# A change to a kernel

A Trainium2 kernel in raw Bass. Each change is traced through the code before it is run; then its result is given, and at the end why.

## The inputs

From the reference program:

~~~python
kernel_name = 'mk_adj_preln_d2_adj_r2_83f32d'
~~~

The reference program's inputs, by name, type and shape:

~~~text
x: float32 [2048, 512]
adj: float32 [2048, 2048]
L0_gnn_adj_scaling_factor: float32 []
L0_gnn_weight: float32 [512, 512]
L0_gnn_wgt_alpha: float32 []
L0_gnn_act_alpha: float32 []
L0_gnn_act_alpha2: float32 []
L1_gnn_rel_pair_index: int32 [10000, 2]
L1_gnn_Wq: float32 [512, 512]
L1_gnn_bq: float32 [512]
L1_gnn_Wk: float32 [512, 512]
L1_gnn_bk: float32 [512]
~~~

## The kernel

This version passes the check below. Parts that the changes do not touch are left out, as marked.

~~~python
from contextlib import ExitStack
import concourse.bass as bass
from concourse import mybir
ALU = mybir.AluOpType
ACT = mybir.ActivationFunctionType
AX_X = mybir.AxisListType.X
F32 = mybir.dt.float32
F32R = mybir.dt.float32r
BF16 = mybir.dt.bfloat16
F16 = mybir.dt.float16
U8 = mybir.dt.uint8
I16 = mybir.dt.int16
I32 = mybir.dt.int32
P = 128
# ... lines 15 to 17 left out
BELOW_ONE = 1.0 - 2.0**-24
S_SCALE, S_WA, S_AA, S_AA2 = range(4)
# ... lines 20 to 26 stand in the diff
    GT = 4
    G = T // GT
    CHUNK = T * P
    PIECE = CHUNK // 4
    NE = pairs.shape[0]
# ... lines 32 to 35 left out
    EARLY = 2
    TURN = 6
# ... lines 38 to 46 stand in the diff
            return ctx.enter_context(nc.sbuf_tensor(name, shape, dt))
        def ps(name, shape, dt):
            return ctx.enter_context(nc.psum_tensor(name, shape, dt))
        def align(at):
            return (at + 31) // 32 * 32
        def over(name, shape, dt, at):
            return nc.alloc_sbuf_tensor_at(name, shape, dt, offset=at)
        def sem(name):
            return ctx.enter_context(nc.semaphore(name))
        x_sb = sb("x_sb", [P, T, D], F32)
# ... lines 57 to 82 stand in the diff
        w_half = sb("w_half", [P, 2], F32)
        w_mv = sb("w_mv", [P, 2], F32)
        w_sm = sb("w_sm", [P, 8], F32)
        xs = sb("xs", [P, EARLY, 2], F32)
        xm = sb("xm", [P, EARLY], F32)
        st = sb("st", [P, T + 1, 6], F32)
        mv = sb("mv", [P, T, 2], F32)
        ve = sb("ve", [P, T], F32)
        minus_half = sb("minus_half", [P, T], F32)
        rs = sb("rs", [P, T], F32)
        nm = sb("nm", [P, T], F32)
        nb = sb("nb", [P, T], F32)
# ... lines 95 to 100 stand in the diff
        wqT_sb = over("wqT_sb", [P, KD, D], F32, parts_at + 4 * row)
        wkT_sb = over("wkT_sb", [P, KD, D], F32, parts_at + 5 * row)
        on_diag = over("on_diag", [P, N], F32, parts_at + 4 * row)
        attn_T = over("attn_T", [P, N], F32, parts_at + 5 * row)
        h2 = over("h2", [P, T, D], F32, raw_at + 3 * row)
        iota = over("iota", [P, N], mybir.dt.int16, w_i_at)
# ... lines 107 to 111 left out
        pair_at = over("pair_at", [P, EC], I32, parts_at + row)
        row_id = sb("row_id", [P, 1], F32)
        soft = sb("soft", [P, 4], F32)
        h_stage, q_stage, hT_stage, out_stage = (ring[:, b, :] for b in range(RING))
# ... lines 116 to 121 stand in the diff
        FIRST = len(first_ln)
        x_loads = [(0, 1), (1, 1), (2, 2)] + [(g * GT, GT) for g in range(1, G)]
# ... lines 124 to 130 stand in the diff
        w_sum = sem("w_sum")
        w_tot = sem("w_tot")
# ... lines 133 to 145 left out
        var_ready = sem("var_ready")
        nm_ready = sem("nm_ready")
        last_var = sem("last_var")
        r_ready = sem("r_ready")
# ... lines 150 to 156 left out
        hqT_bounded = sem("hqT_bounded")
        sup_in_psum = sem("sup_in_psum")
        z_ready = sem("z_ready")
        sup_ready = sem("sup_ready")
        sup_h_ready = sem("sup_h_ready")
# ... lines 162 to 166 left out
        screened = sem("screened")
        chunk_used = sem("chunk_used")
        acc_done = sem("acc_done")
        x1_ready = sem("x1_ready")
# ... lines 171 to 224 left out
        def wait_lo_piece(eng, p):
            if p == 0:
                eng.wait_ge(lo_by_pool, 1)
            else:
                eng.wait_ge(lo_piece, p)
        def wait_hi(eng, k):
            if k <= GT:
                eng.wait_ge(hi_piece, 4 * (k + 1))
            else:
                eng.wait_ge(hi_ready, k - GT)
        def wait_lo(eng, k):
            if k <= GT:
                wait_lo_piece(eng, 4 * k + 3)
                if k == 0:
# ... lines 239 to 255 stand in the diff
            return eng.If(eng.value_load(flag[0:1, 0:1]) > 0)
        def one_ahead(eng, *sems):
            for s, step in sems:
                eng.sem_inc(s, step)
        @block.sync
        def _(sp):
# ... lines 262 to 265 left out
            def load_w(k):
                sp.dma_start(w_sb[:, k, :], weight[k * P:(k + 1) * P, :]).then_inc(w_in[k], 16)
            def load_adj(k):
# ... lines 269 to 275 stand in the diff
                else:
                    sp.wait_ge(last_out_ready, 2)
                cols = slice(0, D) if t < T - 1 else halves[1]
                sp.dma_start(out[t * P:(t + 1) * P, cols], ring[:, t % RING, cols]).then_inc(out_stored[t % RING], 16)
# ... lines 280 to 283 left out
            load_adj(0)
            load_x(3)
            load_adj(1)
# ... lines 287 to 292 stand in the diff
                    wait_hT(sp, j - 2)
# ... lines 294 to 313 stand in the diff
                with sp.Fori(0, T) as t:
                    sp.wait_ge(g_x1, t + 1)
                    sp.dma_start(raw[:, 2, :], adj_u[bass.ds(t * P, P), :]).then_inc(g_adj_in, 16)
                sp.dma_start(wqT_sb[:, :, :], wq_t.rearrange("(k p) o -> p k o", p=P)).then_inc(g_weights_in, 16)
                sp.dma_start(wkT_sb[:, :, :], wk_t.rearrange("(k p) o -> p k o", p=P)).then_inc(g_weights_in, 16)
                sp.dma_start(bias_q[:, :], bq).then_inc(g_weights_in, 16)
                sp.dma_start(bias_k[:, :], bk).then_inc(g_weights_in, 16)
                sp.dma_start(pair_sb[0:EP, :, :], pairs.rearrange("(p c) s -> p c s", p=EP)).then_inc(g_pairs_in, 16)
                sp.wait_ge(g_zeroed, 1)
# ... lines 323 to 333 left out
        def _(act):
            def split_piece(p):
# ... lines 336 to 339 left out
                cols = slice(q * PIECE, (q + 1) * PIECE)
                nc.scalar.activation(hi[:, k % PARTS, cols], raw[:, k % RAW, cols], ACT.Copy,
                                     accum_out=low[:, p:p + 1]).then_inc(hi_piece, 1)
            def split_hi(k):
                act.wait_ge(adj_in[k % RAW], 16 * (k // RAW + 1))
                wait_part_free(act, k)
                at = 4 * (GT + 1) + k - GT - 1
                nc.scalar.activation(hi[:, k % PARTS, :], raw[:, k % RAW, :], ACT.Copy,
                                     accum_out=low[:, at:at + 1]).then_inc(hi_ready, 1)
            def screen_ones(k):
                act.wait_ge(adj_in[k % RAW], 16 * (k // RAW + 1))
                if k:
                    act.wait_ge(screened, k)
                nc.scalar.activation(junk[:, :], raw[:, k % RAW, :], ACT.Relu, bias=below[:, :],
                                     accum_out=screen[:, k:k + 1]).then_inc(screened, 1)
# ... lines 355 to 361 left out
            def round_h(j):
                act.wait_ge(nb_ready, first_no(j) - EARLY)
                if SLOTS <= j < SLOTS + TURN:
                    act.wait_ge(hqT_in_psum, j - SLOTS + 1)
                elif j >= SLOTS + TURN:
                    act.wait_ge(h_turned[j % 2], 16 * ((j - SLOTS - TURN) // 2 + 1))
                nc.scalar.activation(h_i[:, j % SLOTS, :], x_sb[:, j, :], ACT.Identity, bias=nb[:, j:j + 1],
                                     scale=rs[:, j:j + 1]).then_inc(h_ready, 1)
            def relu_sup(j):
                act.wait_ge(sup_in_psum, j + 1)
                if j >= 2:
# ... lines 373 to 380 stand in the diff
                                     bias=nm[:, t:t + 1]).then_inc(yp_ready, 1)
# ... lines 382 to 384 left out
            def sums(t):
# ... lines 386 to 388 left out
                nc.scalar.activation(early_junk, x_sb[:, t, :], ACT.Copy, accum_out=xs[:, t, 0:1]).then_inc(x_summed, 1)
# ... lines 390 to 407 left out
            split_piece(2)
# ... lines 409 to 414 stand in the diff
                for t in (j + 1, j + 2):
# ... lines 416 to 419 left out
                elif j <= T:
                    split_piece(2 * j - T + 2)
# ... lines 422 to 445 stand in the diff
                one_ahead(act, (g_qk_ready, 1))
# ... lines 447 to 467 left out
        def _(pool):
# ... lines 469 to 471 left out
            nc.gpsimd.affine_select(out=ident[:, :], in_=ident[:, :], compare_op=ALU.not_equal, fill=1.0,
                                    base=0, pattern=[[-1, P]], channel_multiplier=1).then_inc(const_ready, 1)
            nc.gpsimd.memset(below[:, :], -BELOW_ONE).then_inc(const_ready, 1)
            nc.gpsimd.memset(minus_half[:, :], -0.5).then_inc(half_ready, 1)
            def centre(n, a, m):
                pool.wait_ge(var_ready, n - EARLY)
                nc.gpsimd.tensor_scalar(nm[:, a:a + m], mv[:, a:a + m, 0], -1.0, None, ALU.mult).then_inc(nm_ready, 1)
# ... lines 479 to 488 left out
            def inverse_root(a, m):
                nc.gpsimd.tensor_tensor(rs[:, a:a + m], ve[:, a:a + m], minus_half[:, 0:m], ALU.pow).then_inc(r_ready, 1)
# ... lines 491 to 494 left out
            def lo_of_piece(p):
                pool.wait_ge(hi_piece, p + 1)
                cols = slice(p * PIECE, (p + 1) * PIECE)
# ... lines 498 to 509 left out
            nc.gpsimd.tensor_scalar(cc(C_W), cc(C_RWA), WGT_LEVELS, None, ALU.mult).then_inc(consts_ready, 1)
            pool.wait_ge(const_part, 2)
            nc.gpsimd.tensor_tensor(cc(C_SUP), cc(C_SUP0), cc(C_RAA2), ALU.mult).then_inc(consts_ready, 1)
            mean_of_sum(1)
            pool.wait_ge(w_var, 1)
            nc.gpsimd.tensor_tensor(ws(W_ROOT), ws(W_VAR), minus_half[:, 0:1], ALU.pow).then_inc(w_root, 1)
            var_of_squares(1)
            inverse_root(1, 1)
            lo_of_piece(0)
            for n in range(EARLY + 1, FIRST + 1):
                a, m = first_ln[n - 1]
                centre(n, a, m)
                inverse_root(a, m)
# ... lines 523 to 536 stand in the diff
                pool.wait_ge(first_stored, 1)
                pool.wait_ge(g_var, 1)
                nc.gpsimd.tensor_tensor(rs[:, :], ve[:, :], minus_half[:, :], ALU.pow).then_inc(g_root, 1)
                nc.gpsimd.memset(raw[:, 0, :], 0.0).then_inc(g_zeroed, 1)
                nc.gpsimd.iota(iota[:, :], pattern=[[1, N]], base=0, channel_multiplier=0,
                               allow_small_or_imprecise_dtypes=True).then_inc(g_iota, 1)
                nc.gpsimd.memset(ident32[:, :], 0.0).then_inc(g_iota, 1)
                nc.gpsimd.iota(row_id[:, :], pattern=[[0, 1]], base=-P, channel_multiplier=1,
                               allow_small_or_imprecise_dtypes=True).then_inc(g_iota, 1)
                pool.wait_ge(g_iota, 3)
                nc.gpsimd.affine_select(out=ident32[:, :], in_=ident32[:, :], compare_op=ALU.not_equal, fill=1.0,
                                        base=0, pattern=[[-1, P]], channel_multiplier=1).then_inc(g_iota, 1)
# ... lines 549 to 560 left out
        def general_vector(dve):
# ... lines 562 to 597 left out
            with dve.Fori(0, T) as t:
                done = [0]
                def chain(ins):
                    done[0] += 1
                    ins.then_inc(g_chain, 1)
                    dve.wait_ge(g_chain, t * STEPS + done[0])
# ... lines 604 to 616 left out
                for h in range(HEADS):
                    dve.wait_ge(g_scores, t * HEADS + (h + 2))
                    for b in range(KD):
                        ins = nc.vector.scalar_tensor_tensor(raw[:, 2, b * D:(b + 1) * D], acc[4 * (h % 2) + b][:, :],
# ... lines 621 to 630 left out
                    else:
                        ins = nc.vector.scalar_tensor_tensor(attn, raw[:, 2, :], soft[:, 3:4], attn, ALU.mult, ALU.add)
# ... lines 633 to 641 left out
        def _(dve):
# ... lines 643 to 647 left out
            def chain(ins):
                dve.wait_ge(dve_chain, step(ins))
# ... lines 650 to 663 left out
            def mean_var(after, a, m):
                dve.wait_ge(dve_chain, after)
                for t in range(a, a + m):
                    ins = nc.vector.bn_aggr(mv[:, t, :], st[:, t, :])
# ... lines 668 to 673 stand in the diff
                nc.vector.tensor_scalar(ve[:, a:a + m], mv[:, a:a + m, 1], EPS, cc(C_IQ2), ALU.add,
                                        ALU.mult).then_inc(var_ready, 1)
            def normalise(n, last):
                variance_in_steps(mean_var(step(last), *first_ln[n - 1]), *first_ln[n - 1])
            def quantise_h(j):
                dve.wait_ge(relu_ready, j + 1)
                dve.wait_ge(r_ready, first_no(j))
                nc.vector.tensor_scalar(h_i[:, j % SLOTS, :], ring[:, j % RING, :], rs[:, j:j + 1], ACT_LEVELS, ALU.mult,
                                        ALU.min).then_inc(hq_ready, 1)
            def bound_hT(j):
# ... lines 684 to 691 left out
                nc.vector.tensor_scalar(h_qT[:, j % 2, :], turned, 0.0, ACT_LEVELS, ALU.max, ALU.min).then_inc(hqT_bounded, 1)
            def quantise_sup(i):
                dve.wait_ge(z_ready, i + 1)
                nc.vector.tensor_scalar(sup_h[:, i, :], z_sup[:, i % 2, :], ACT_LEVELS, None, ALU.min).then_inc(sup_h_ready, 1)
                nc.vector.tensor_scalar(sup[:, i, :], z_sup[:, i % 2, :], ACT_LEVELS, None, ALU.min).then_inc(sup_ready, 1)
            def lo_of_piece(p):
                k, q = p // 4, p % 4
                dve.wait_ge(hi_piece, p + 1)
# ... lines 700 to 712 stand in the diff
                n = FIRST + len(second_ln)
                dve.wait_ge(out_stored[t % RING], 16 * (t // RING))
                relu_at = step(nc.vector.tensor_scalar(ring[:, t % RING, :], x_sb[:, t, :], mv[:, t, 0:1], 0.0,
                                                       ALU.subtract, ALU.max))
                dve.wait_ge(r_ready, n)
                dve.wait_ge(dve_chain, relu_at)
                for cols in halves:
                    nc.vector.scalar_tensor_tensor(ring[:, t % RING, cols], ring[:, t % RING, cols], rs[:, t:t + 1], x_sb[:, t, cols],
                                                   ALU.mult, ALU.add).then_inc(last_out_ready, 1)
# ... lines 722 to 724 left out
            def round_w(k):
                nc.vector.tensor_scalar(w_i[:, k, :], w_sb[:, k, 0:D], ws(W_MEAN), ws(W_SCALE), ALU.subtract,
                                        ALU.mult).then_inc(dve_chain, 1)
                done[0] += 1
                return done[0]
# ... lines 730 to 735 stand in the diff
            nc.vector.bn_aggr(w_half[:, :], w_st[:, 0:KD // 2, :].rearrange("p k s -> p (k s)")).then_inc(w_sum, 1)
# ... lines 737 to 805 left out
            normalise(first_no(13), stats(13))
# ... lines 807 to 830 stand in the diff
                sources = ([(t, acc[t % 8], slice(0, D)) for t in range(a, a + m)] if s < T else
                           [(a, bank, cols) for bank, cols in last_halves])
                for n, (t, bank, cols) in enumerate(sources):
                    dve.wait_ge(acc_done, a + n + 1)
                    nc.vector.scalar_tensor_tensor(x_sb[:, t, cols], bank[:, cols], cc(C_OUT), x_sb[:, t, cols],
                                                   ALU.mult, ALU.add).then_inc(x1_ready, 1)
                    if s == T:
                        dve.wait_ge(x1_ready, a + n + 1)
# ... lines 839 to 843 left out
                if s < T:
                    for t in range(a, a + m):
                        dve.wait_ge(x1_ready, t + 1)
                        ins = stats(t)
                    variance(mean_var(step(ins), a, m), a, m)
                else:
                    dve.wait_ge(dve_chain, step(ins))
                    nc.vector.bn_aggr(mv[:, a, :], st[:, a:a + 2, :].rearrange("p h s -> p (h s)")).then_inc(last_var, 1)
                    dve.wait_ge(last_var, 1)
# ... lines 853 to 866 stand in the diff
                if s + 1 == T:
                    dve.wait_ge(flag_sum, 1)
                    nc.vector.tensor_copy(flag[:, :], acc[0][:, 0:1]).then_inc(flag_ready, 1)
# ... lines 870 to 872 left out
        def _(pe):
# ... lines 874 to 895 left out
            def aggregate_first(j, rows=range(GT)):
# ... lines 897 to 902 left out
                pe.wait_ge(sup_ready, j + 1)
                wait_lo_piece(pe, j)
                for t in rows:
                    at = (j % GT) * GT + t
                    ins = nc.tensor.matmul(acc[t][:, :], part(lo, k % PARTS, at), sup[:, j, :], start=False, stop=(j == T - 1))
                    if j == T - 1:
# ... lines 909 to 917 stand in the diff
                    if t == T - 1 and cols is halves[1]:
                        pe.wait_ge(x1_ready, T - 2)
# ... lines 920 to 925 stand in the diff
                                               start=False, stop=(j == T - 1))
                    ins.then_inc(acc_done, 1)
            pe.wait_ge(const_ready, 2)
# ... lines 929 to 958 left out
            for t in range(GT, T):
                if t == T - 1:
# ... lines 961 to 967 stand in the diff
                with pe.Fori(0, T) as t:
# ... lines 969 to 1013 left out
def kernel(x, adj, L0_gnn_adj_scaling_factor, L0_gnn_weight, L0_gnn_wgt_alpha, L0_gnn_act_alpha, L0_gnn_act_alpha2,
# ... lines 1015 to 1018 left out
    x, adj = np.asarray(x), np.asarray(adj)
    N, D = x.shape
    T, GT = N // P, 4
# ... lines 1022 to 1027 stand in the diff
    arrays = {
        "x": np.ascontiguousarray(x),
# ... lines 1030 to 1035 stand in the diff
        "bq": np.ascontiguousarray(np.asarray(L1_gnn_bq).reshape(D // P, P).T),
        "wk_t": np.ascontiguousarray(np.asarray(L1_gnn_Wk).T),
        "bk": np.ascontiguousarray(np.asarray(L1_gnn_bk).reshape(D // P, P).T),
    }
    nc = bacc.Bacc("TRN2", target_bir_lowering=False, num_devices=1)
# ... lines 1041 to 1046 stand in the diff
~~~

## The check

Each version is built for the chip and then run in the instruction-level simulator with its race detector on. The run must end, and the outputs must be finite and agree with the reference within bounds. A version can fail by a data race, a semaphore race, a deadlock, NaN or inf, wrong values, a read of memory that it has not written, or a refusal by the build. The simulator fills memory that was never written with NaN and refuses most reads of bytes that still belong to an earlier tile.

## Change 1, to the kernel above

~~~diff
--- before.py
+++ after.py
@@ -20,7 +20,10 @@
 C_RSC, C_RWA, C_RAA, C_RAA2, C_QIN, C_SUP0, C_SUP, C_OUT0, C_OUT, C_W, C_IQ, C_IQ2 = range(12)
 W_MEAN, W_D, W_SQ, W_ND, W_VAR, W_ROOT, W_SCALE, W_BIAS = range(8)
 LOW_SUM = -32768.0
-def gnn_kernel(nc, x, adj, adj_t, adj_u, weight, pairs, wq_t, bq, wk_t, bk, is_pair, out):
+SPARSE = (9, 11, 13, 14)
+LISTS = 8
+PICKED = 48
+def gnn_kernel(nc, x, adj, adj_t, adj_u, adj_g, weight, pairs, wq_t, bq, wk_t, bk, is_pair, sup_d, at_d, out):
     N, D = x.shape
     T = N // P
     KD = D // P
@@ -38,9 +41,19 @@
     AHEAD = 8
     SLOTS = 4
     WARM_SUMS, WARM_FIRST, WARM_T = 16, 4, (18, 0)
-    RAW = 7
-    PARTS = 3
+    RAW = 5
+    PARTS = 2
     RING = 4
+    S = len(SPARSE)
+    NB = 4
+    BATCHES = S // NB
+    BLOCKS = LISTS * PICKED // P
+    SPAN = N // LISTS
+    HALF = CHUNK // 2
+    dense_late = [t for t in range(GT, T) if t not in SPARSE]
+    ND = GT + len(dense_late)
+    LOOK = 4
+    NARROW, WIDE, LATE = 4, 2, 3
     ctx = ExitStack()
     with ctx:
         def sb(name, shape, dt):
@@ -57,26 +70,34 @@
         sup_at = align(nc.sbuf_base)
         sup = sb("sup", [P, T, D], F32R)
         raw_at = align(nc.sbuf_base)
-        raw = sb("raw", [P, RAW, CHUNK], F32)
+        raw = sb("raw", [P, RAW + 2, CHUNK], F32)
         parts_at = align(nc.sbuf_base)
         hi = sb("hi", [P, PARTS, CHUNK], F16)
         lo = sb("lo", [P, PARTS, CHUNK], F32R)
+        wide = sb("wide", [P, WIDE, BLOCKS * D], F32R)
         sup_h = sb("sup_h", [P, T, D], F16)
         w_at = align(nc.sbuf_base)
         w_sb = sb("w_sb", [P, KD, D + 4], F32)
         w_i_at = align(nc.sbuf_base)
         w_i = sb("w_i", [P, KD, D], I16)
+        w_q_at = align(nc.sbuf_base)
         w_q = sb("w_q", [P, KD, D], BF16)
-        ring = sb("ring", [P, RING, D], F32)
         h_i = sb("h_i", [P, SLOTS, D], I16)
         h_qT = sb("h_qT", [P, 2, D], BF16)
         z_sup = sb("z_sup", [P, 2, D], I16)
+        ring = sb("ring", [P, RING, D], F32)
         ident = sb("ident", [P, P], BF16)
         ones = sb("ones", [P, P], F32)
         cn = sb("cn", [P, 12], F32)
         below = sb("below", [P, 1], F32)
-        screen = sb("screen", [P, T], F32)
-        low = sb("low", [P, 4 * (GT + 1) + T - GT - 1], F32)
+        screen = sb("screen", [P, ND], F32)
+        low = sb("low", [P, 4 * (GT + 1) + ND - GT - 1], F32)
+        most = sb("most", [P, NB, T], F32)
+        node = sb("node", [P, S, T], BF16)
+        value = sb("value", [P, 2, NB * LISTS], BF16)
+        base = sb("base", [P, 9], F32)
+        beyond = sb("beyond", [P, 2 * BATCHES], F32)
+        at_sb = sb("at_sb", [P, BATCHES, 2, NB * BLOCKS], I32)
         ones_row = sb("ones_row", [P, 4], F32)
         flag = sb("flag", [P, 1], I32)
         w_st = sb("w_st", [P, KD, 6], F32)
@@ -95,6 +116,14 @@
         h_iT = over("h_iT", [P, 2, KD, P], I16, w_at)
         junk = over("junk", [P, CHUNK], U8, w_i_at)
         early_junk = ring[:, 2, :]
+        picked_late = over("picked_late", [P, LATE, (BLOCKS + 1) * P], F32, w_at + 4 * (D + 8))
+        rest_early = over("rest_early", [P, NB, (BLOCKS + 1) * P], F32R, raw_at + (RAW + 1) * CHUNK * 4)
+        rest_late = over("rest_late", [P, LATE, (BLOCKS + 1) * P], F32R, w_at + 4 * (D + 8))
+        high = over("high", [P, 2, (BLOCKS + 1) * P], F16, w_i_at + CHUNK)
+        narrow = over("narrow", [P, NARROW, BLOCKS * D], F16, w_q_at)
+        members = over("members", [P, SPAN], F32, w_at)
+        found = over("found", [P, PICKED], F32, w_at + 4 * SPAN)
+        found_at = over("found_at", [P, 2, PICKED], I32, w_at + 4 * SPAN + 4 * PICKED)
         row = 4 * N
         kT = over("kT", [P, KD, N], F32, sup_at)
         qT = over("qT", [P, KD, N], F32, parts_at)
@@ -116,6 +145,7 @@
         acc = [ps(f"acc{b}", [P, D], F32) for b in range(8)]
         ps_S = [acc[6], acc[7]]
         psT = [acc[4][:, :].bitcast(BF16)[:, 0:D], acc[5][:, :].bitcast(BF16)[:, 0:D]]
+        psL = [acc[5][:, :].bitcast(BF16)[:, 0:SPAN], acc[3][:, :].bitcast(BF16)[:, 0:SPAN]]
         psT_i = [acc[4][:, :].bitcast(I16)[:, 0:D], acc[5][:, :].bitcast(I16)[:, 0:D]]
         first_ln = [(0, 1), (1, 1)] + [(t, 2) for t in range(2, T, 2)]
         second_ln = [(0, GT)] + [(t, 1) for t in range(GT, T)]
@@ -124,7 +154,27 @@
         x_in = [sem(f"x_in{n}") for n in range(len(x_loads))]
         w_in = [sem(f"w_in{k}") for k in range(KD)]
         adj_in = [sem(f"adj_in{b}") for b in range(RAW)]
+        half_in = [sem(f"half_in{b}") for b in range(4)]
         const_ready = sem("const_ready")
+        node_part = sem("node_part")
+        node_ready = sem("node_ready")
+        base_ready = sem("base_ready")
+        flagged = sem("flagged")
+        value_ready = sem("value_ready")
+        listed = sem("listed")
+        members_in = sem("members_in")
+        found_ready = sem("found_ready")
+        beyond_ready = sem("beyond_ready")
+        at_out = [sem(f"at_out{b}") for b in range(BATCHES)]
+        at_in = [sem(f"at_in{b}") for b in range(BATCHES)]
+        sup_stored = sem("sup_stored")
+        rows_in = [sem(f"rows_in{n}") for n in range(S)]
+        own_in = [sem(f"own_in{n}") for n in range(S)]
+        sup_in = [sem(f"sup_in{n}") for n in range(S)]
+        high_ready = sem("high_ready")
+        rest_ready = sem("rest_ready")
+        wide_ready = sem("wide_ready")
+        centred = sem("centred")
         half_ready = sem("half_ready")
         ident_zero = sem("ident_zero")
         dve_chain = sem("dve_chain")
@@ -239,17 +289,42 @@
                     eng.wait_ge(lo_by_pool, 1)
             else:
                 eng.wait_ge(lo_ready, k - GT)
+        def ordinal(t):
+            return GT + dense_late.index(t)
+        def tile_of(k):
+            return k if k < GT else dense_late[k - GT]
         def wait_part_free(eng, k):
             if PARTS <= k < PARTS + GT - 1:
                 eng.wait_ge(chunk_used, k - PARTS + 1)
             elif k >= PARTS:
-                eng.wait_ge(acc_done, k - PARTS + 1)
+                eng.wait_ge(acc_done, tile_of(k - PARTS) + 1)
+        def half_slot(n):
+            return n % 4 if n < 2 * NB else n % 2
+        def half_place(n):
+            b = half_slot(n)
+            return raw[:, RAW + b // 2, b % 2 * HALF:(b % 2 + 1) * HALF]
+        def half_round(n):
+            return len([m for m in range(n + 1) if half_slot(m) == half_slot(n)])
+        def picked(n):
+            if n < NB:
+                return raw[:, RAW + 1, n * (BLOCKS + 1) * P:(n + 1) * (BLOCKS + 1) * P]
+            if n < NB + LATE:
+                return picked_late[:, n - NB, :]
+            return picked(n - NB - LATE)
+        def rest(n):
+            if n < NB:
+                return rest_early[:, n, :]
+            if n < NB + LATE:
+                return rest_late[:, n - NB, :]
+            return rest(n - NB - LATE)
+        def wait_used(eng, n):
+            eng.wait_ge(acc_done, SPARSE[n] + 1)
         halves = [slice(0, D // 2), slice(D // 2, D)]
         last_halves = [(acc[(T - 1) % 8], halves[0]), (acc[(T - 3) % 8], halves[1])]
         def first_no(t):
             return next(n + 1 for n, (a, m) in enumerate(first_ln) if a <= t < a + m)
         def second_no(t):
-            return FIRST + next(n + 1 for n, (a, m) in enumerate(second_ln) if a <= t < a + m)
+            return next(n + 1 for n, (a, m) in enumerate(second_ln) if a <= t < a + m)
         block = ctx.enter_context(nc.Block())
         def general(eng):
             eng.wait_ge(flag_ready, 1)
@@ -269,7 +344,30 @@
                 if k >= RAW:
                     wait_lo(sp, k - RAW)
                     sp.wait_ge(screened, k - RAW + 1)
-                sp.dma_start(raw[:, k % RAW, :], adj_t[k]).then_inc(adj_in[k % RAW], 16)
+                sp.dma_start(raw[:, k % RAW, :], adj_t[tile_of(k)]).then_inc(adj_in[k % RAW], 16)
+            def load_half(n):
+                if n >= 4:
+                    sp.wait_ge(flagged, n - 3 if n < 2 * NB else n - 1)
+                cols = slice(n % 2 * HALF, (n % 2 + 1) * HALF)
+                sp.dma_start(half_place(n), adj_t[SPARSE[n // 2], :, cols]).then_inc(half_in[half_slot(n)], 16)
+            def load_own(n):
+                t = SPARSE[n]
+                if n < NB:
+                    sp.wait_ge(flagged, 2 * NB)
+                elif n >= NB + LATE:
+                    wait_used(sp, n - NB - LATE)
+                sp.dma_start(picked(n)[:, BLOCKS * P:], adj_t[t, :, t * P:(t + 1) * P]).then_inc(own_in[n], 16)
+            def store_sup(j):
+                sp.wait_ge(sup_h_ready, j + 1)
+                sp.dma_start(sup_d[1 + j * P:1 + (j + 1) * P, :], sup_h[:, j, :]).then_inc(sup_stored, 16)
+            def turn_lists(b):
+                sp.wait_ge(found_ready, 2 * (b + 1))
+                sp.dma_start(at_d[b].rearrange("y (q s) -> q y s", s=PICKED),
+                             found_at[0:NB * LISTS, :, :]).then_inc(at_out[b], 16)
+                sp.wait_ge(at_out[b], 16)
+                for y in range(2):
+                    sp.dma_start(at_sb[:, b, y, :].rearrange("p (n j) -> p n j", j=BLOCKS),
+                                 at_d[b, y].rearrange("(n p j) -> p n j", n=NB, j=BLOCKS)).then_inc(at_in[b], 16)
             def store(t):
                 if t < T - 1:
                     sp.wait_ge(out_ready, t + 1)
@@ -287,6 +385,8 @@
             load_x(4)
             load_adj(2)
             load_x(5)
+            for n in range(4):
+                load_half(n)
             for j in range(TURN, T):
                 wait_h(sp, j)
                 if j >= TURN + 2:
@@ -294,20 +394,34 @@
                 sp.dma_start_transpose(h_iT[:, j % 2, :, :], h_i[:, j % SLOTS, :]).then_inc(h_turned[j % 2], 16)
                 if j == 11:
                     load_adj(GT)
-            nxt = GT + 1
+                store_sup(j - TURN)
+                if j >= T - 2:
+                    load_half(4 + j - T + 2)
+            sp.dma_start(sup_d[0:1, :], sup_h[0:1, 0, :]).then_inc(sup_stored, 16)
+            load_half(6)
+            store_sup(T - TURN)
+            load_adj(GT + 1)
+            store_sup(T - TURN + 1)
+            load_half(7)
+            for j in range(T - TURN + 2, T):
+                store_sup(j)
+            for n in range(min(S, NB + LATE)):
+                load_own(n)
+            turn_lists(0)
+            nxt = GT + 2
             for s in range(GT, T):
-                upto = min(T, RAW + 2 * (s - GT + 1))
+                upto = min(ND, RAW + 2 + (s - GT))
                 while nxt < upto:
                     load_adj(nxt)
                     nxt += 1
                 for t in (range(GT) if s == GT else [s - 1]):
                     store(t)
             sp.wait_ge(flag_ready, 1)
-            found = sp.value_load(flag[0:1, 0:1])
+            met = sp.value_load(flag[0:1, 0:1])
             store(T - 1)
             for b in range(RING):
                 sp.wait_ge(out_stored[b], 16 * (T // RING + (b == (T - 1) % RING)))
-            with sp.If(found > 0):
+            with sp.If(met > 0):
                 one_ahead(sp, (g_out_stored, 16))
                 sp.sem_inc(first_stored, 1)
                 sp.dma_start(x_sb[:, :, :], x.rearrange("(t p) d -> p t d", p=P)).then_inc(g_x_in, 16)
@@ -373,8 +487,19 @@
                     act.wait_ge(sup_ready, j - 1)
                 nc.scalar.activation(z_sup[:, j % 2, :], ps_S[j % 2][:, :], ACT.Relu,
                                      scale=cn[:, C_SUP:C_SUP + 1]).then_inc(z_ready, 1)
+            def split_high(n):
+                act.wait_ge(own_in[n], 16)
+                act.wait_ge(rows_in[n], 16 * BLOCKS)
+                if n >= 2:
+                    wait_used(act, n - 2)
+                nc.scalar.activation(high[:, n % 2, :], picked(n), ACT.Copy).then_inc(high_ready, 1)
+            def widen(n):
+                act.wait_ge(sup_in[n], 16 * BLOCKS)
+                if n >= WIDE:
+                    wait_used(act, n - WIDE)
+                nc.scalar.activation(wide[:, n % WIDE, :], narrow[:, n % NARROW, :], ACT.Copy).then_inc(wide_ready, 1)
             def relu2(t):
-                act.wait_ge(nm_ready, second_no(t))
+                act.wait_ge(centred, second_no(t))
                 if t >= RING:
                     act.wait_ge(out_stored[t % RING], 16 * (t // RING))
                 nc.scalar.activation(ring[:, t % RING, :], x_sb[:, t, :], ACT.Relu,
@@ -409,6 +534,7 @@
             split_piece(3)
             relu_sup(2)
             round_h(4)
+            seen = 0
             for j in range(4, T + 2):
                 if j <= T:
                     relu_sup(j - 1)
@@ -422,24 +548,26 @@
                     split_piece(2 * j - T + 3)
                 if j == 8:
                     act.dma_start(raw[:, 3, :], adj_t[3]).then_inc(adj_in[3], 16)
+                if j in (10, 13):
+                    if j == 10:
+                        act.wait_ge(const_ready, 3)
+                    screen_ones(seen)
+                    seen += 1
                 if j == T + 1:
                     split_hi(GT + 1)
-            act.wait_ge(const_ready, 3)
-            seen = 0
             for s in range(GT, T):
                 a, m = second_ln[s - GT]
-                if s + 2 < T:
-                    split_hi(s + 2)
-                upto = min(s + 3, T, 2 * (s - GT + 1))
-                if seen < upto:
+                if s + 2 < T and s + 2 not in SPARSE:
+                    split_hi(ordinal(s + 2))
+                elif s + 2 < T:
+                    split_high(SPARSE.index(s + 2))
+                    widen(SPARSE.index(s + 2))
+                if seen < ND:
                     screen_ones(seen)
                     seen += 1
                 for t in range(a, a + m):
                     relu2(t)
-                while seen < upto:
-                    screen_ones(seen)
-                    seen += 1
-            assert seen == T
+            assert seen == ND
             act.wait_ge(last_out_ready, 1)
             act.dma_start(out[(T - 1) * P:, halves[0]], ring[:, (T - 1) % RING, halves[0]]).then_inc(out_stored[(T - 1) % RING], 16)
             with general(act):
@@ -523,14 +651,63 @@
                 pool.wait_ge(nm_ready, n)
                 pool.wait_ge(r_ready, n)
                 nc.gpsimd.tensor_tensor(nb[:, a:a + m], nm[:, a:a + m], rs[:, a:a + m], ALU.mult).then_inc(nb_ready, 1)
+                if a == 8:
+                    nc.gpsimd.iota(node.rearrange("p n (l e) -> p n l e", e=2), pattern=[[0, S], [0, LISTS], [P, 2]], base=1,
+                                   channel_multiplier=1, allow_small_or_imprecise_dtypes=True).then_inc(node_part, 1)
+                    pool.wait_ge(node_part, 1)
+                    for own in range(S):
+                        nc.gpsimd.memset(node[:, own, SPARSE[own]:SPARSE[own] + 1], 0.0).then_inc(node_ready, 1)
+            nc.gpsimd.iota(base[:, 0:1], pattern=[[0, 1]], base=0, channel_multiplier=SPAN + 1,
+                           allow_small_or_imprecise_dtypes=True).then_inc(base_ready, 1)
+            nc.gpsimd.iota(base[:, 1:2], pattern=[[0, 1]], base=0, channel_multiplier=1,
+                           allow_small_or_imprecise_dtypes=True).then_inc(base_ready, 1)
+            pool.wait_ge(base_ready, 2)
+            for n in range(1, NB):
+                nc.gpsimd.tensor_scalar(base[:, 1 + n:2 + n], base[:, 1:2], float(n * LISTS), -float(LISTS), ALU.is_ge,
+                                        ALU.mult).then_inc(base_ready, 1)
+            pool.wait_ge(base_ready, NB + 1)
+            nc.gpsimd.tensor_tensor(base[:, 5:7], base[:, 1:3], base[:, 3:5], ALU.add).then_inc(base_ready, 1)
+            pool.wait_ge(base_ready, NB + 2)
+            nc.gpsimd.tensor_tensor(base[:, 7:8], base[:, 5:6], base[:, 6:7], ALU.add).then_inc(base_ready, 1)
+            pool.wait_ge(base_ready, NB + 3)
+            nc.gpsimd.tensor_scalar(base[:, 8:9], base[:, 7:8], float(SPAN), None, ALU.mult).then_inc(base_ready, 1)
             nc.gpsimd.tensor_tensor(cc(C_OUT0), cc(C_RSC), scs(S_SCALE), ALU.mult).then_inc(const_part, 1)
             pool.wait_ge(const_part, 3)
             nc.gpsimd.tensor_scalar(cc(C_OUT), cc(C_OUT0), 1.0 / ACT_LEVELS, scs(S_AA2), ALU.mult,
                                     ALU.mult).then_inc(const_out, 1)
+            def gather_rows(n):
+                b, m = n // NB, n % NB
+                pool.wait_ge(at_in[b], 32)
+                if n < NB:
+                    pool.wait_ge(flagged, 2 * NB)
+                elif n >= NB + LATE:
+                    wait_used(pool, n - NB - LATE)
+                for j in range(BLOCKS):
+                    nc.gpsimd.indirect_dma_start(
+                        picked(n)[:, j * P:(j + 1) * P], None, adj_g,
+                        bass.IndirectOffsetOnAxis(ap=at_sb[:, b, 0, m * BLOCKS + j:m * BLOCKS + j + 1], axis=0),
+                    ).then_inc(rows_in[n], 16)
+            def gather_sup(n):
+                b, m = n // NB, n % NB
+                if n == 0:
+                    pool.wait_ge(sup_stored, 16 * (T + 1))
+                    pool.wait_ge(sup_ready, T)
+                if n >= NARROW:
+                    wait_used(pool, n - NARROW)
+                for j in range(BLOCKS):
+                    nc.gpsimd.indirect_dma_start(
+                        narrow[:, n % NARROW, j * D:(j + 1) * D], None, sup_d,
+                        bass.IndirectOffsetOnAxis(ap=at_sb[:, b, 1, m * BLOCKS + j:m * BLOCKS + j + 1], axis=0),
+                    ).then_inc(sup_in[n], 16)
+            gathered = 0
             for s in range(GT, T):
-                n = FIRST + 1 + s - GT
-                centre(n, *second_ln[s - GT])
-                inverse_root(*second_ln[s - GT])
+                a, m = second_ln[s - GT]
+                pool.wait_ge(var_ready, FIRST - EARLY + 1 + s - GT)
+                inverse_root(a, m)
+                while gathered < S and SPARSE[gathered] <= s + LOOK + 1:
+                    gather_rows(gathered)
+                    gather_sup(gathered)
+                    gathered += 1
             pool.wait_ge(last_var, 1)
             nc.gpsimd.tensor_tensor(rs[:, T - 1:T], mv[:, T - 1, 1:2], minus_half[:, 0:1], ALU.pow).then_inc(r_ready, 1)
             with general(pool):
@@ -668,6 +845,7 @@
                 return step(ins)
             def variance(after, a, m):
                 dve.wait_ge(dve_chain, after)
+                nc.vector.tensor_scalar(nm[:, a:a + m], mv[:, a:a + m, 0], -1.0, None, ALU.mult).then_inc(centred, 1)
                 nc.vector.tensor_scalar(ve[:, a:a + m], mv[:, a:a + m, 1], EPS, None, ALU.add).then_inc(var_ready, 1)
             def variance_in_steps(after, a, m):
                 dve.wait_ge(dve_chain, after)
@@ -700,13 +878,49 @@
                 cols = slice(q * PIECE, (q + 1) * PIECE)
                 nc.vector.tensor_tensor(lo[:, k % PARTS, cols], raw[:, k % RAW, cols],
                                         hi[:, k % PARTS, cols], ALU.subtract).then_inc(lo_piece, 1)
+            def flag_half(n):
+                dve.wait_ge(half_in[half_slot(n)], 16 * half_round(n))
+                nc.vector.tensor_reduce(most[:, n // 2 % NB, n % 2 * T // 2:(n % 2 + 1) * T // 2],
+                                        half_place(n).rearrange("p (k i) -> p k i", i=P), AX_X, ALU.max,
+                                        apply_absolute_value=True).then_inc(flagged, 1)
+            def list_values(b):
+                dve.wait_ge(node_ready, S)
+                dve.wait_ge(flagged, 2 * NB * (b + 1))
+                nc.vector.scalar_tensor_tensor(
+                    value.rearrange("p e (n l) -> p e n l", n=NB), most.rearrange("p n (l e) -> p e n l", e=2), 0.0,
+                    node[:, b * NB:(b + 1) * NB, :].rearrange("p n (l e) -> p e n l", e=2), ALU.is_gt,
+                    ALU.mult).then_inc(value_ready, 1)
+                nc.vector.tensor_reduce(beyond[:, b:b + 1], most.rearrange("p n k -> p (n k)"), AX_X,
+                                        ALU.max).then_inc(beyond_ready, 1)
+            def take_members(b):
+                dve.wait_ge(listed, b + 1)
+                nc.vector.tensor_copy(members[0:NB * LISTS, :], psL[b][0:NB * LISTS, :]).then_inc(members_in, 1)
+                dve.wait_ge(members_in, b + 1)
+            def find(r):
+                rows, cols = slice(0, NB * LISTS), slice(8 * r, 8 * r + 8)
+                chain(nc.vector.max(found[rows, cols], members[rows, :]))
+                chain(nc.vector.match_replace(members[rows, :], found[rows, cols], members[rows, :], 0.0))
+            def find_places(b):
+                rows = slice(0, NB * LISTS)
+                dve.wait_ge(base_ready, NB + 4)
+                if b:
+                    dve.wait_ge(at_out[b - 1], 16)
+                nc.vector.tensor_scalar(found_at[rows, 0, :], found[rows, :], base[rows, 0:1], float(b * NB * LISTS * (SPAN + 1)),
+                                        ALU.add, ALU.add).then_inc(found_ready, 1)
+                nc.vector.tensor_scalar(found_at[rows, 1, :], found[rows, :], base[rows, 8:9], None, ALU.add).then_inc(found_ready, 1)
+                nc.vector.tensor_reduce(beyond[rows, BATCHES + b:BATCHES + b + 1], members[rows, :], AX_X,
+                                        ALU.max).then_inc(beyond_ready, 1)
+            def split_rest(n):
+                dve.wait_ge(high_ready, n + 1)
+                nc.vector.tensor_tensor(rest(n), picked(n), high[:, n % 2, :],
+                                        ALU.subtract).then_inc(rest_ready, 1)
             def split_lo(k):
                 wait_hi(dve, k)
                 nc.vector.tensor_tensor(lo[:, k % PARTS, :], raw[:, k % RAW, :], hi[:, k % PARTS, :],
                                         ALU.subtract).then_inc(lo_ready, 1)
             def result(t):
                 dve.wait_ge(yp_ready, t + 1)
-                dve.wait_ge(r_ready, second_no(t))
+                dve.wait_ge(r_ready, FIRST + second_no(t))
                 nc.vector.scalar_tensor_tensor(ring[:, t % RING, :], ring[:, t % RING, :], rs[:, t:t + 1], x_sb[:, t, :],
                                                ALU.mult, ALU.add).then_inc(out_ready, 1)
             def last_result(t):
@@ -730,6 +944,7 @@
             def clip_w(k):
                 nc.vector.tensor_scalar(w_q[:, k, :], w_i[:, k, :], WGT_LEVELS, -WGT_LEVELS, ALU.min,
                                         ALU.max).then_inc(wq_ready, 1)
+            nc.vector.memset(beyond[:, :], 0.0).then_inc(beyond_ready, 1)
             w_stats(0)
             first_constants()
             chain(w_stats(1))
@@ -807,24 +1022,37 @@
             bound_hT(9)
             quantise_sup(8)
             lo_of_piece(8)
+            flag_half(0)
             stats(14)
             bound_hT(10)
             quantise_sup(9)
             lo_of_piece(9)
             normalise(first_no(15), stats(15))
+            flag_half(1)
             for j in range(11, T + 2):
                 if j < T:
                     bound_hT(j)
                 if j <= T:
                     quantise_sup(j - 1)
                     lo_of_piece(j - 1)
+                if j in (11, 12) or 13 < j < T + 2:
+                    flag_half(j - 9 if j < 13 else j - 10)
                 if j == T:
                     lo_of_piece(T)
                     lo_of_piece(T + 1)
                 if j == T + 1:
+                    list_values(0)
                     lo_of_piece(T + 2)
                     lo_of_piece(T + 3)
+                    take_members(0)
+                    find(0)
+                    find(1)
+                    find(2)
                     split_lo(GT + 1)
+                    find(3)
+                    find(4)
+                    find(5)
+                    find_places(0)
             dve.wait_ge(const_out, 1)
             for s in range(GT, T + 1):
                 a, m = second_ln[s - GT]
@@ -853,14 +1081,20 @@
                 if s == T:
                     last_result(a)
                     break
-                if s + 2 < T:
-                    split_lo(s + 2)
+                if s + 2 < T and s + 2 not in SPARSE:
+                    split_lo(ordinal(s + 2))
+                elif s + 2 < T:
+                    split_rest(SPARSE.index(s + 2))
                 for t in range(a, a + m):
                     result(t)
                 if s + 2 == T:
-                    dve.wait_ge(screened, T)
+                    dve.wait_ge(screened, ND)
+                    dve.wait_ge(beyond_ready, 2 * BATCHES + 1)
+                    nc.vector.tensor_scalar(beyond[:, 0:BATCHES], beyond[:, 0:BATCHES], 1.0, None, ALU.is_ge)
                     nc.vector.tensor_reduce(ones_row[:, 2:3], low[:, :], AX_X, ALU.min)
-                    chain(nc.vector.reduce_sum(ones_row[:, 0:1], screen[:, 0:T], AX_X))
+                    chain(nc.vector.reduce_sum(ones_row[:, 0:1], screen[:, 0:ND], AX_X))
+                    chain(nc.vector.reduce_sum(ones_row[:, 1:2], beyond[:, :], AX_X))
+                    chain(nc.vector.tensor_tensor(ones_row[:, 0:1], ones_row[:, 0:1], ones_row[:, 1:2], ALU.add))
                     chain(nc.vector.tensor_scalar(ones_row[:, 3:4], ones_row[:, 2:3], LOW_SUM, None, ALU.is_lt))
                     nc.vector.scalar_tensor_tensor(ones_row[:, 1:2], ones_row[:, 0:1], 0.0, ones_row[:, 3:4], ALU.is_gt,
                                                    ALU.add).then_inc(row_counted, 1)
@@ -909,9 +1143,42 @@
                         ins.then_inc(acc_done, 1)
                 if j % GT == GT - 1 and j < T - 1 and rows[-1] == GT - 1:
                     ins.then_inc(chunk_used, 1)
+            def list_members(b):
+                pe.wait_ge(value_ready, b + 1)
+                if b == 0:
+                    pe.wait_ge(hqT_bounded, TURN - 1)
+                else:
+                    pe.wait_ge(x1_ready, GT)
+                for e in range(2):
+                    ins = nc.tensor.transpose(psL[b][0:NB * LISTS, e * P:(e + 1) * P], value[:, e, :], ident[:, :])
+                ins.then_inc(listed, 1)
+            def aggregate_picked(t):
+                n = SPARSE.index(t)
+                pe.wait_ge(high_ready, n + 1)
+                if t >= 8:
+                    pe.wait_ge(x1_ready, t - 8 + 1)
+                own = slice(BLOCKS * P, (BLOCKS + 1) * P)
+                for bank, cols in [(acc[t % 8], slice(0, D))] if t < T - 1 else last_halves:
+                    if t == T - 1 and cols is halves[1]:
+                        pe.wait_ge(x1_ready, T - 2)
+                    nc.tensor.matmul(bank[:, cols], high[:, n % 2, own], sup_h[:, t, cols], start=True, stop=False)
+                    pe.wait_ge(sup_in[n], 16 * BLOCKS)
+                    for j in range(BLOCKS):
+                        nc.tensor.matmul(bank[:, cols], high[:, n % 2, j * P:(j + 1) * P],
+                                         narrow[:, n % NARROW, j * D + cols.start:j * D + cols.stop], start=False, stop=False)
+                    pe.wait_ge(rest_ready, n + 1)
+                    nc.tensor.matmul(bank[:, cols], rest(n)[:, own], sup[:, t, cols], start=False, stop=False)
+                    pe.wait_ge(wide_ready, n + 1)
+                    for j in range(BLOCKS):
+                        ins = nc.tensor.matmul(bank[:, cols], rest(n)[:, j * P:(j + 1) * P],
+                                               wide[:, n % WIDE, j * D + cols.start:j * D + cols.stop],
+                                               start=False, stop=(j == BLOCKS - 1))
+                    ins.then_inc(acc_done, 1)
             def aggregate(t):
-                k = t
+                k = ordinal(t)
                 wait_hi(pe, k)
+                if t == 5:
+                    pe.wait_ge(members_in, 1)
                 if t >= 8:
                     pe.wait_ge(x1_ready, t - 8 + 1)
                 for bank, cols in [(acc[t % 8], slice(0, D))] if t < T - 1 else last_halves:
@@ -920,6 +1187,8 @@
                     for j in range(T):
                         nc.tensor.matmul(bank[:, cols], part(hi, k % PARTS, j), sup_h[:, j, cols],
                                          start=(j == 0), stop=False)
+                    if t == GT:
+                        list_members(0)
                     wait_lo(pe, k)
                     for j in range(T):
                         ins = nc.tensor.matmul(bank[:, cols], part(lo, k % PARTS, j), sup[:, j, cols],
@@ -961,7 +1230,10 @@
                     pe.wait_ge(row_counted, 1)
                     pe.wait_ge(x1_ready, 9)
                     nc.tensor.matmul(acc[0][:, 0:1], ones[:, :], ones_row[:, 1:2], start=True, stop=True).then_inc(flag_sum, 1)
-                aggregate(t)
+                if t in SPARSE:
+                    aggregate_picked(t)
+                else:
+                    aggregate(t)
             with general(pe):
                 one_ahead(pe, (g_projected, 1), (g_scores, 1), (g_attnT_in_psum, 1), (g_out_in_psum, 1))
                 pe.wait_ge(first_stored, 1)
@@ -1022,6 +1294,8 @@
     blocks = adj.reshape(T, P, T, P).transpose(0, 3, 2, 1)
     first = blocks[:GT].reshape(GT, P, T // GT, GT, P).transpose(2, 1, 3, 0, 4).reshape(T // GT, P, T * P)
     adj_t = np.ascontiguousarray(np.concatenate([first, blocks[GT:].reshape(T - GT, P, T * P)]))
+    spans = adj.reshape(T, P, LISTS, N // LISTS).transpose(0, 2, 3, 1)[list(SPARSE)]
+    adj_g = np.ascontiguousarray(np.pad(spans, ((0, 0), (0, 0), (1, 0), (0, 0))).reshape(-1, P))
     adj_u = np.ascontiguousarray(blocks.reshape(N, N))
     scalars = np.stack([np.asarray(v) for v in (L0_gnn_adj_scaling_factor, L0_gnn_wgt_alpha, L0_gnn_act_alpha,
                                                 L0_gnn_act_alpha2)])
@@ -1030,6 +1304,7 @@
         "adj": np.ascontiguousarray(adj),
         "adj_t": adj_t,
         "adj_u": adj_u,
+        "adj_g": adj_g,
         "weight": np.concatenate([np.asarray(L0_gnn_weight), np.tile(scalars, (D, 1))], axis=1),
         "pairs": np.ascontiguousarray(L1_gnn_rel_pair_index),
         "wq_t": np.ascontiguousarray(np.asarray(L1_gnn_Wq).T),
@@ -1041,6 +1316,8 @@
     args = [nc.dram_tensor(n, a.shape, mybir.dt.from_np(a.dtype), kind="ExternalInput").ap() for n, a in arrays.items()]
     out = nc.dram_tensor("out", x.shape, F32, kind="ExternalOutput").ap()
     is_pair = nc.dram_tensor("is_pair", (N, N), F32, kind="Internal").ap()
-    gnn_kernel(nc, *args, is_pair, out)
+    sup_d = nc.dram_tensor("sup_d", (N + 1, D), F16, kind="Internal").ap()
+    at_d = nc.dram_tensor("at_d", (len(SPARSE) // 4, 2, 4 * LISTS * PICKED), I32, kind="Internal").ap()
+    gnn_kernel(nc, *args, is_pair, sup_d, at_d, out)
     r = run_bass_kernel_spmd(nc, [arrays], core_ids=[0])
     return r.results[0]["out"]
~~~

### Trace

1. Hunks, in order.
 - Constants SPARSE, LISTS and PICKED, and new DRAM arguments adj_g, sup_d, at_d.
 - RAW 7→5, PARTS 3→2, and derived sizes.
 - SBUF: raw keeps 7 chunks, `wide` is new, `ring` moves, small tiles and overlays on w_sb, w_i, w_q and raw[6] are added.
 - psL on banks 5 and 3.
 - 32 new semaphores.
 - Helper waits; second_no loses FIRST.
 - SP: half loads, sup stores, list turn, load order.
 - ACT: split_high, widen, screening moved.
 - Pool: node and base constants, gathers; centring leaves.
 - DVE: flags, lists, finds, split_rest, flag sum.
 - PE: list_members, aggregate_picked, ordinals.
 - Host: adj_g and internal DRAM.

2. Sizes. The tile indices and bank use fit T=16, N=2048, D=512, KD=4. Then S=4, NB=4, BATCHES=1, BLOCKS=3, SPAN=256, dense_late=[4,5,6,7,8,10,12,15], ND=12. hi+lo lose 12288 bytes per partition and `wide` gains 2·1536·4=12288. The small tiles add about 0.65 KiB. The full total cannot be formed from the printed lines.

3. Overlays. narrow is 4·1536·2=12288 bytes at w_q_at; w_q 4096 + h_i 4096 + h_qT 2048 + z_sup 2048 = 12288, so it stops where the moved ring begins. high is 2048 bytes after junk's 2048, inside w_i's 4096. members, found and found_at end at w_at+1600, below the scalar columns at 2048. Is h_iT, also at w_at, still read? take_members follows bound_hT(15) on DVE and waits `listed`, which follows value_ready, a later DVE instruction. Closed. narrow's first gather waits `sup_ready, T`, and every reader of w_q, h_i, h_qT and z_sup precedes that.

4. Half loads. Slots n%4; half 4 waits flagged 1, half 7 waits 4; flag_half(4) waits half_in[0] at 32. DVE issues flags 0 and 1 before its loop, 2 and 3 at j=11,12, then 4..7 at j=14..17. SP issues halves 4 and 5 at j=14,15 and 6 and 7 after its loop. Does half 7 stall behind `load_adj(GT + 1)`? That needs chunk 0's lo and screened 1. ACT screens chunk 0 at j=10, so the order completes.

5. SP's `store_sup(j - TURN)` inside the transpose loop: at j=14 it needs sup 8. DVE does quantise_sup(8) after bound_hT(9), which needs transpose 9 and `sup_in_psum` 8. No cycle there.

6. PARTS=2. Chunks 2,3,4 wait chunk_used 1,2,3; chunk 5 waits acc_done tile_of(3)+1=4; k=9 waits 8; k=10 waits 9; k=11 waits tile_of(9)+1=11. The counts match. Could ACT's earlier wait for aggregate_first(3) close a cycle with PE's supports? The PE order there is left out, so it cannot be settled; the data needed (sup 3 and lo piece 3) come earlier on DVE.

7. Late loads. SP at step s loads k=s+2: k=6 at s=4, k=11 at s=9, slots k%5. Load 7 needs screened 3. ACT has screens 0 and 1 at j=10,13, then one per s: screen 2 at s=4, screen 11 at s=13. The assert seen==12 holds. The low column for k=11 is 20+11-5=26, inside 27.

8. List values. node is 1+p+128e, at most 256, exact in BF16; own columns are zeroed and node_ready reaches 4. most and node as "p e n l" merge n and l (strides 16 and 2·8), a legal small pattern. PE transposes [128,32] twice into bank 5, columns 0:128 and 128:256. The wait there is `hqT_bounded, TURN - 1`, 5: is bound_hT(5), a reader of bank 5, covered? Yes, by that count alone, since the first call to raise it is bound_hT(1); also, value_ready comes from DVE after bound_hT(15), and the Trainium skill's PSUM page gives VectorE a strict FIFO queue; DVE has also waited on intervening chain steps and its flags. Closed. The transposes clear bits only in bank 5, while the open group is in bank 4.

9. Does PE–DVE deadlock around the lists? PE reaches list_members after aggregate(4)'s hi part, needing hi_piece 20 only. DVE issues list_values and the last lo pieces, then waits `listed`. PE aggregate(5) waits members_in. This progresses. split_lo(5) between finds waits ACT's acc_done 4, which PE had before aggregate(4).

10. Finds. Each max and match_replace is chained. Six rounds of 8 give 48; after exhaustion they give zeros. base_ready runs 2, 5, 6, 7, 8, matching NB+1..NB+4. base[:,8] is 256·(p mod 8) for p<32, base[:,0] is 257·p. The largest adj_g index is 31·257+256=8223, of 8224 rows; the largest sup_d index is 2048, of 2049. A zero pick lands on the padded zero row and a finite stored sup row; row 0 is stored too, giving sup_stored 16·17.

11. Turning. at_d is written and waited at 16, then read twice, at_in 32, which the gathers wait for. "(q s)" and "(n p j)" both span 1536, and tile n owns 8·48=384 entries. adj_g and sup_d use the same order, so products pair up. The Trainium skill's DMA page says only a full completion count means landed; rows_in and sup_in wait 48 for three DMAs, own_in 16 for one.

12. Sparse tile 9. Pool gathers at s=4, ACT splits at s=7, DVE writes rest over picked after high_ready, and PE waits high, sup_in, rest and wide. Is raw[6] still a half slot when picked is loaded? Both loaders wait flagged 8. n=2 reuses high and wide slot 0 after acc_done 10; n=3 reuses slot 1 after acc_done 12. DVE's read of the old high is behind rest_ready, hence behind acc_done. The own block uses sup_h and sup column t and its node entry is zero, so nothing counts twice.

13. Removed centre: nm is now DVE's, and relu2 waits `centred, second_no(t)` from 1. Pool's var_ready wait equals the old n-EARLY. result adds FIRST back. The old nm readers lie behind nb and h.

14. Flag. beyond_ready: memset 1, list 1, places 1, total 3=2·BATCHES+1. The unsignalled is_ge write is read by reduce_sum only after the chain wait on a later DVE instruction. Lists that overflow 48 leave a positive member and select the general path. `found` on SP became `met`, so the tile's name is not shadowed.

15. Weighing. No printed line fails. The riskiest access is the gather into raw[6] and the in-place rest, closed by `flagged, 2 * NB` and high_ready. The unsettled points are the hidden PE order under PARTS=2 and total space. The forecast is a pass, with a hang as the leading alternative.

Verdict before the run: it passes the check (chance of passing: 75 in 100).

### Result

The version passed the check. It also gave the right result on a Trainium2 chip.

## Why change 1 passed

A near version was refused by the build:

~~~text
ValueError: I-720: Engine Pool is invalid for TensorScalarPtr instruction. Must be DVE. A scalar_tensor_tensor runs only on the Vector engine (DVE), and the compiler refuses the program. Use nc.vector.scalar_tensor_tensor
  line 1312, in kernel: gnn_kernel(nc, *args, is_pair, sup_d, at_d, out)
  line 585, in gnn_kernel: @block.gpsimd
  line 650, in _: nc.gpsimd.scalar_tensor_tensor(base[:, 2:3], base[:, 1:2], float(n * LISTS), base[:, 2:3], ALU.is_ge,
~~~

From that version to this one (the hunks that bear on the fault; 10 others are left out):

~~~diff
--- before.py
+++ after.py
@@ -96,5 +96,5 @@
         node = sb("node", [P, S, T], BF16)
         value = sb("value", [P, 2, NB * LISTS], BF16)
-        base = sb("base", [P, 4], F32)
+        base = sb("base", [P, 9], F32)
         beyond = sb("beyond", [P, 2 * BATCHES], F32)
         at_sb = sb("at_sb", [P, BATCHES, 2, NB * BLOCKS], I32)
@@ -635,24 +645,4 @@
             inverse_root(1, 1)
             lo_of_piece(0)
-            nc.gpsimd.iota(node.rearrange("p n (l e) -> p n l e", e=2), pattern=[[0, S], [0, LISTS], [P, 2]], base=1,
-                           channel_multiplier=1, allow_small_or_imprecise_dtypes=True).then_inc(node_part, 1)
-            nc.gpsimd.iota(base[:, 0:1], pattern=[[0, 1]], base=0, channel_multiplier=SPAN + 1,
-                           allow_small_or_imprecise_dtypes=True).then_inc(base_ready, 1)
-            nc.gpsimd.iota(base[:, 1:2], pattern=[[0, 1]], base=0, channel_multiplier=1,
-                           allow_small_or_imprecise_dtypes=True).then_inc(base_ready, 1)
-            pool.wait_ge(node_part, 1)
-            for n in range(S):
-                nc.gpsimd.memset(node[:, n, SPARSE[n]:SPARSE[n] + 1], 0.0).then_inc(node_ready, 1)
-            pool.wait_ge(base_ready, 2)
-            nc.gpsimd.tensor_scalar(base[:, 2:3], base[:, 1:2], float(LISTS), None, ALU.is_ge).then_inc(base_ready, 1)
-            for n in range(2, NB):
-                pool.wait_ge(base_ready, n + 1)
-                nc.gpsimd.scalar_tensor_tensor(base[:, 2:3], base[:, 1:2], float(n * LISTS), base[:, 2:3], ALU.is_ge,
-                                               ALU.add).then_inc(base_ready, 1)
-            pool.wait_ge(base_ready, NB + 1)
-            nc.gpsimd.scalar_tensor_tensor(base[:, 3:4], base[:, 2:3], -float(LISTS), base[:, 1:2], ALU.mult,
-                                           ALU.add).then_inc(base_ready, 1)
-            pool.wait_ge(base_ready, NB + 2)
-            nc.gpsimd.tensor_scalar(base[:, 1:2], base[:, 3:4], float(SPAN), None, ALU.mult).then_inc(base_ready, 1)
             for n in range(EARLY + 1, FIRST + 1):
                 a, m = first_ln[n - 1]
@@ -662,4 +652,24 @@
                 pool.wait_ge(r_ready, n)
                 nc.gpsimd.tensor_tensor(nb[:, a:a + m], nm[:, a:a + m], rs[:, a:a + m], ALU.mult).then_inc(nb_ready, 1)
+                if a == 8:
+                    nc.gpsimd.iota(node.rearrange("p n (l e) -> p n l e", e=2), pattern=[[0, S], [0, LISTS], [P, 2]], base=1,
+                                   channel_multiplier=1, allow_small_or_imprecise_dtypes=True).then_inc(node_part, 1)
+                    pool.wait_ge(node_part, 1)
+                    for own in range(S):
+                        nc.gpsimd.memset(node[:, own, SPARSE[own]:SPARSE[own] + 1], 0.0).then_inc(node_ready, 1)
+            nc.gpsimd.iota(base[:, 0:1], pattern=[[0, 1]], base=0, channel_multiplier=SPAN + 1,
+                           allow_small_or_imprecise_dtypes=True).then_inc(base_ready, 1)
+            nc.gpsimd.iota(base[:, 1:2], pattern=[[0, 1]], base=0, channel_multiplier=1,
+                           allow_small_or_imprecise_dtypes=True).then_inc(base_ready, 1)
+            pool.wait_ge(base_ready, 2)
+            for n in range(1, NB):
+                nc.gpsimd.tensor_scalar(base[:, 1 + n:2 + n], base[:, 1:2], float(n * LISTS), -float(LISTS), ALU.is_ge,
+                                        ALU.mult).then_inc(base_ready, 1)
+            pool.wait_ge(base_ready, NB + 1)
+            nc.gpsimd.tensor_tensor(base[:, 5:7], base[:, 1:3], base[:, 3:5], ALU.add).then_inc(base_ready, 1)
+            pool.wait_ge(base_ready, NB + 2)
+            nc.gpsimd.tensor_tensor(base[:, 7:8], base[:, 5:6], base[:, 6:7], ALU.add).then_inc(base_ready, 1)
+            pool.wait_ge(base_ready, NB + 3)
+            nc.gpsimd.tensor_scalar(base[:, 8:9], base[:, 7:8], float(SPAN), None, ALU.mult).then_inc(base_ready, 1)
             nc.gpsimd.tensor_tensor(cc(C_OUT0), cc(C_RSC), scs(S_SCALE), ALU.mult).then_inc(const_part, 1)
             pool.wait_ge(const_part, 3)
@@ -893,15 +903,15 @@
             def find_places(b):
                 rows = slice(0, NB * LISTS)
-                dve.wait_ge(base_ready, NB + 3)
+                dve.wait_ge(base_ready, NB + 4)
                 if b:
                     dve.wait_ge(at_out[b - 1], 16)
                 nc.vector.tensor_scalar(found_at[rows, 0, :], found[rows, :], base[rows, 0:1], float(b * NB * LISTS * (SPAN + 1)),
                                         ALU.add, ALU.add).then_inc(found_ready, 1)
-                nc.vector.tensor_scalar(found_at[rows, 1, :], found[rows, :], base[rows, 1:2], None, ALU.add).then_inc(found_ready, 1)
+                nc.vector.tensor_scalar(found_at[rows, 1, :], found[rows, :], base[rows, 8:9], None, ALU.add).then_inc(found_ready, 1)
                 nc.vector.tensor_reduce(beyond[rows, BATCHES + b:BATCHES + b + 1], members[rows, :], AX_X,
                                         ALU.max).then_inc(beyond_ready, 1)
             def split_rest(n):
                 dve.wait_ge(high_ready, n + 1)
-                nc.vector.tensor_tensor(picked(n).bitcast(F32R), picked(n), high[:, n % 2, :],
+                nc.vector.tensor_tensor(rest(n), picked(n), high[:, n % 2, :],
                                         ALU.subtract).then_inc(rest_ready, 1)
             def split_lo(k):
~~~

The easiest place to break was the Pool arithmetic behind the gather indices. `find_places` adds `base[rows, 8:9]` to the found values, and for rows 0 to 31 that column must hold 256·(p mod 8). The natural form, a compare-and-add fused in one `scalar_tensor_tensor`, is not legal on Pool.

The near version used `nc.gpsimd.scalar_tensor_tensor(base[:, 2:3], base[:, 1:2], float(n * LISTS), base[:, 2:3], ALU.is_ge,`. The build refused it: "Engine Pool is invalid for TensorScalarPtr instruction. Must be DVE." The rule comes from the message.

The passing version computes each threshold with `nc.gpsimd.tensor_scalar(base[:, 1 + n:2 + n], base[:, 1:2], float(n * LISTS), -float(LISTS), ALU.is_ge,` giving -8·(p ≥ 8n) for n = 1, 2, 3. Two `tensor_tensor` adds then form p mod 8 in column 7, and a multiply by `float(SPAN)` gives column 8. `base` therefore grew from 4 to 9 columns. The waits follow: `base_ready` reaches 2, 5, 6, 7 and 8, and `dve.wait_ge(base_ready, NB + 4)` asks for 8.

The remaining `scalar_tensor_tensor` calls that are printed stand on `nc.vector`. This version passed the simulator check and gave the right result on a chip.

The trace in hindsight. Step 10 came nearest the deciding place: it recounts `base_ready` as 2, 5, 6, 7, 8 and column 8 as 256·(p mod 8) for p below 32, both right. It checks values and counts but does not ask whether each Pool instruction is legal, which is exactly what the near version failed on; that risk was left open. Step 6 rested on left-out PE order, and step 2 left the space total unformed. The pass settles both for this version: it built, and it ended without a hang.

To carry over. When a change adds small index arithmetic on Pool, check each instruction kind against its engine before its values: the build refuses `scalar_tensor_tensor` there, while the `tensor_scalar` and `tensor_tensor` forms used here were accepted.
